# A change to a kernel

A Trainium2 kernel in raw Bass. Each change is traced through the code before it is run; then its result is given, and at the end why.

## The inputs

From the reference program:

~~~python
kernel_name = 'mk_seq_postln_d1_jaxref_r8_bf8b39'
~~~

The reference program's inputs, by name, type and shape:

~~~text
L0_attn_batch: float32 [16, 256, 128]
L0_attn_Wq: float32 [128, 128]
L0_attn_Wk: float32 [128, 128]
L0_attn_Wv: float32 [128, 128]
L0_attn_Wo: float32 [128, 128]
L0_attn_omega: float32 [128, 64]
L0_attn_W1: float32 [128, 512]
L0_attn_b1: float32 [512]
L0_attn_W2: float32 [512, 128]
L0_attn_b2: float32 [128]
L0_attn_gamma: float32 [128]
L0_attn_beta: float32 [128]
L0_ffn_router_w1: float32 [128, 128]
L0_ffn_router_w2: float32 [128, 16]
L0_ffn_w1: float32 [16, 128, 256]
L0_ffn_w2: float32 [16, 128, 256]
L0_ffn_w3: float32 [16, 256, 128]
~~~

## The kernel

This version passes the check below. Parts that the changes do not touch are left out, as marked.

~~~python
from contextlib import ExitStack
import concourse.bass as bass
from concourse import mybir
ALU = mybir.AluOpType
ACT = mybir.ActivationFunctionType
AX = mybir.AxisListType
F32 = mybir.dt.float32
F32R = mybir.dt.float32r
BF16 = mybir.dt.bfloat16
I32 = mybir.dt.int32
U32 = mybir.dt.uint32
ds = bass.ds
P = 128
INNER_EPS = 1e6
FEAT_EPS = 1e-6
LN_EPS = 1e-5
WEIGHT_EPS = 1e-9
EXP_MAX = 1e38
def post_ln_block(nc, x, Wq, Wk, Wv, Wo, omega, W1, b1, W2, b2, gamma, beta,
                  router_w1, router_w2, w1, w2, w3, out):
    B, S, D = x.shape
    M, DH = omega.shape
    H = D // DH
    FF = W1.shape[1]
    FC = FF // P
    E, _, EF = w1.shape
    EC = EF // P
    HID = router_w1.shape[1]
    T = S // P
    CAP = 2 * S // E
    G = B * E // P
    BG = B // G
    EQ = P // CAP
    CH = E // EQ
    SLOTS = E * CAP
    ES = B * CAP
    NP = 3
    NF = 2 * H
    assert D == P and M == P and T == 2 and H == 2 and S == 256 and HID == P
    assert SLOTS == 512 and ES == 512 and B % 2 == 0 and E % EQ == 0 and G == 2
    SCALE = float(DH) ** -0.25
    FEAT_SCALE = float(M) ** -0.5
    with ExitStack() as ctx:
        early = ctx.enter_context(ExitStack())
        def sb(name, shape, dt=F32, stack=ctx):
            return stack.enter_context(nc.sbuf_tensor(name, shape, dt))
        def eb(name, shape, dt=F32):
            return sb(name, shape, dt, early)
        def sem(name):
            return ctx.enter_context(nc.semaphore(name))
        bank = [ctx.enter_context(nc.psum_tensor(f"bank{n}", [P, 2, 512], F32)) for n in range(4)]
        def ps(n):
            return bank[n // 2][:, n % 2, :]
# ... lines 54 to 59 left out
        iota_i = sb("iota_i", [P, S], I32)
        iota = sb("iota", [P, S])
        tok_i = sb("tok_i", [P, T], I32)
        tok = sb("tok", [P, T])
# ... lines 64 to 87 left out
        r3 = sb("r3", [P, G, E, CAP], BF16)
        slot_tok = sb("slot_tok", [P, B * CH])
        slot_w = sb("slot_w", [P, B // EQ, E])
        wgv = [sb(f"wgv{m}", [P, 2, 2, EF]) for m in range(2)]
# ... lines 92 to 145 left out
        inputs.close()
        y_all = sb("y_all", [P, CH, B // EQ, EQ, NP, D], BF16)
        xg_end = sb("xg_end", [P, 2 * T * SLOTS + 2 * E * B * CAP - B * CH * NP * D // 2])
        wh = [sb(f"wh{k}", [P, 2, EF], F32R) for k in range(2)]
        wl = [sb(f"wl{k}", [P, 2, EF], F32R) for k in range(2)]
# ... lines 151 to 154 left out
        hm = [sb(f"hm{k}", [P, EC, ES]) for k in range(2)]
        ys = [sb(f"ys{k}", [P, B // EQ, D]) for k in range(2)]
        rest = [sb(f"rest{k}", [P, B // EQ, D]) for k in range(2)]
        parts = [sb(f"parts{j}", [P, B // EQ, NP, D], BF16) for j in range(EQ)]
        onehot = sb("onehot", [P, B, CH, S], BF16)
        y3 = [sb(f"y3{j}", [P, T, D]) for j in range(4)]
        minus_mean = [sb(f"minus_mean{j}", [P, T]) for j in range(4)]
# ... lines 162 to 192 left out
        s_g = sem("s_g"); s_xgh = sem("s_xgh"); s_xgl = sem("s_xgl")
        s_ewgv = [sem(f"s_ewgv{m}") for m in range(2)]; s_ewdn = [sem(f"s_ewdn{m}") for m in range(2)]
        s_wh = sem("s_wh"); s_wl = sem("s_wl")
        s_gv0 = sem("s_gv0"); s_gv1 = sem("s_gv1"); s_sg0 = sem("s_sg0"); s_sg1 = sem("s_sg1")
        s_h0 = sem("s_h0"); s_h1a = sem("s_h1a"); s_h1 = sem("s_h1"); s_yp = sem("s_yp"); s_ys = sem("s_ys")
        s_b1 = sem("s_b1"); s_r1 = sem("s_r1"); s_b2 = sem("s_b2"); s_b3 = sem("s_b3")
        s_perm = [sem(f"s_perm{j}") for j in range(EQ)]
        s_onehot = sem("s_onehot"); s_c = sem("s_c"); s_y3 = sem("s_y3"); s_st3 = sem("s_st3")
        s_mv3 = sem("s_mv3"); s_ve3 = sem("s_ve3"); s_rstd3 = sem("s_rstd3"); s_fin = sem("s_fin")
        s_mean3 = sem("s_mean3"); s_centred = sem("s_centred")
        s_out = [sem(f"s_out{j}") for j in range(4)]
        def after(eng, s, n):
            if isinstance(n, int) and n < 0:
                return
            eng.wait_ge(s, n + 1)
        def live(n, count):
            return not isinstance(n, int) or 0 <= n < count
        def pipeline(eng, body, count, before, behind, turn=2, lo=4):
            hi = (count - before) // turn * turn
            for i in range(-before, lo):
                body(i, i // turn, i % turn)
            with eng.Fori(lo // turn, hi // turn) as h:
                for k in range(turn):
                    body(h * turn + k, h, k)
            for i in range(hi, count + behind):
                body(i, i // turn, i % turn)
        AHEAD = 2
        block = ctx.enter_context(nc.Block())
        @block.sync
        def _(sp):
            x_t = x.rearrange("b (t p) d -> b p t d", p=P)
            def fixed(n):
                return n if isinstance(n, int) else sp.snap(n)
            for h in range(H):
                sp.dma_start(om_raw[:, h, :], omega).then_inc(s_ld_feat, 16)
            sp.dma_start(w_raw[:, 0, :], Wq).then_inc(s_ld_feat, 16)
            sp.dma_start(w_raw[:, 1, :], Wk).then_inc(s_ld_feat, 16)
            sp.dma_start(wf1[:], W1).then_inc(s_ld_f1, 16)
            with nc.allow_non_contiguous_dma(reason="bias and scale vectors as columns"):
                sp.dma_start(b1c[:], b1.rearrange("(c p) -> p c", p=P)).then_inc(s_ld_f1, 16)
                sp.dma_start(gam[:], gamma.rearrange("(p a) -> p a", a=1)).then_inc(s_ld_f1, 16)
# ... lines 234 to 237 left out
            def load_gate_value(e, m):
                e = ds(fixed(e), 2)
                for n, w in enumerate((w1, w2)):
                    sp.dma_start(wgv[m][:, :, n, :], w[e].rearrange("e d f -> d e f")).then_inc(s_ewgv[m], 16)
            def load_down(e, m):
                sp.dma_start(wdn[m][:].rearrange("p e c d -> p (e c) d"),
                             w3[ds(fixed(e), 2)].rearrange("e (c p) d -> p (e c) d", p=P)).then_inc(s_ewdn[m], 16)
            def loads(i, k):
                after(sp, s_xt, i - 2)
                sp.dma_start(xs[k][:], x[ds(i, 1)].rearrange("b (t p) d -> p (b t) d", p=P)).then_inc(s_xs[k], 16)
            def rows(b):
                after(sp, s_lgs, b)
                row = b % BG * E
                sp.dma_start(lg[row:row + E, b // BG, :], lgs[b % 2][:]).then_inc(s_lst[b % 2], 16)
# ... lines 252 to 260 left out
            def regroup(c, j):
                chunk, done = ds(fixed(c + 0), 1), fixed(c * EQ + (j + 1))
                sp.wait_ge(s_b3, done)
                for r in range(EQ):
                    sp.dma_start(y_all[CAP * j:CAP * (j + 1), chunk, :, r, :, :].rearrange("p c q n d -> p (c q) (n d)"),
                                 parts[j][CAP * r:CAP * (r + 1), :, :, :].rearrange("p q n d -> p q (n d)")).then_inc(s_perm[j], 16)
            def reload(c, m):
                def free(s, e, load, m):
                    if isinstance(e, int) and e + EQ >= E:
                        return
                    done = fixed(e + 2)
                    sp.wait_ge(s, done)
                    load(e + EQ, m)
                free(s_wl, c * EQ + (2 * m + 2), load_gate_value, 1 - m)
                free(s_yp, c * EQ + 2 * m, load_down, m)
            def turn(c):
                for j in range(EQ):
                    if j % 2 == 0:
                        reload(c, j // 2)
                    regroup(c, j)
            sp.wait_ge(s_wl, 2)
            load_gate_value(EQ, 0)
            with sp.Fori(0, CH - 2) as c:
                turn(c)
            for c in range(CH - 2, CH):
                turn(c)
            with sp.Fori(0, B // 4) as h:
                for j in range(4):
                    b, done = sp.snap(h * 4 + j), sp.snap(h * 4 + (j + 1))
                    sp.wait_ge(s_fin, done)
                    sp.dma_start(out[ds(b, 1)].rearrange("b (t p) d -> p (b t) d", p=P), outs[j][:]).then_inc(s_out[j], 16)
            for j in range(4):
                sp.wait_ge(s_out[j], 16 * (B // 4))
        @block.gpsimd
        def _(pool):
# ... lines 296 to 301 left out
            for k in range(2):
                pool.memset(vs[k][:, :, :, D:D + 1], 1.0).then_inc(s_const, 1)
            pool.iota(iota_i[:], pattern=[[1, S]], base=0, channel_multiplier=0).then_inc(s_const, 1)
            pool.iota(tok_i[:], pattern=[[P, T]], base=0, channel_multiplier=1).then_inc(s_const, 1)
            pool.wait_ge(s_const, 10)
            pool.affine_select(out=ident[:], in_=ident[:], compare_op=ALU.not_equal, fill=1.0,
# ... lines 308 to 310 left out
            def inv_std(i, s_var, s_eps, s_done, q, eps):
                after(pool, s_var, i)
                pool.tensor_tensor(ve[q][:], mv[q][:, :, 1], eps[:], ALU.add).then_inc(s_eps, 1)
                after(pool, s_eps, i)
                pool.tensor_tensor(rstd[q][:], ve[q][:], minus_half[:], ALU.pow).then_inc(s_done, 1)
            def layer(i, h, k):
                if live(i, B):
                    if isinstance(i, int) and i == 0:
                        pool.wait_ge(s_ld_f2, 16 * (1 + T))
                        pool.wait_ge(s_x_all, 16 * T)
                    after(pool, s_y2, i - 2)
                    pool.tensor_tensor(resid[k][:].unsqueeze(1), x_all[:, ds(i, 1), :],
                                       b2r[:].rearrange("p t d -> p (t d)").unsqueeze(1), ALU.add).then_inc(s_resid, 1)
                if live(i - 2, B):
                    n = i - 2
                    after(pool, s_x2, n)
                    pool.tensor_copy(x2_all[:, ds(n, 1), :],
                                     x2s[k][:].rearrange("p t d -> p (t d)").unsqueeze(1)).then_inc(s_x2cp, 1)
                if live(i, B):
                    after(pool, s_zhat, i - 1)
                    inv_std(i, s_mv, s_ve, s_rstd, 2, inner_eps)
                if live(i - 1, B):
                    after(pool, s_x2, i - 3)
                    inv_std(i - 1, s_mv2, s_ve2, s_rstd2, 1 - k, ln_eps)
            pipeline(pool, layer, B, 2, 2)
            def gather(i, h, j):
                k = j % 2
                if live(i + 1, B):
                    after(pool, s_x2h, i + 1)
                    after(pool, s_g, i - 1)
                    pool.tensor_tensor(x2l[1 - k][:].rearrange("p t d -> p (t d)").unsqueeze(1), x2_all[:, ds(i + 1, 1), :],
                                       x2h[1 - k][:].bitcast(F32).rearrange("p t d -> p (t d)").unsqueeze(1),
                                       ALU.subtract).then_inc(s_x2l, 1)
            pipeline(pool, gather, B, 1, 0, 4)
            def expert(e, h, j):
                k = j % 2
                if live(e, E):
                    after(pool, s_wh, e)
                    after(pool, s_gv1, e - 2)
                    pool.tensor_tensor(wl[k][:], wgv[j // 2][:, j % 2], wh[k][:].bitcast(F32), ALU.subtract).then_inc(s_wl, 1)
            pipeline(pool, expert, E, 0, 0, EQ)
            def scatter(i, h, j):
                if live(i, B):
                    after(pool, s_mv3, i)
                    after(pool, s_fin, i - 4)
                    pool.tensor_tensor(minus_mean[j][:], mv[j][:, :, 0], minus_one[:], ALU.mult).then_inc(s_mean3, 1)
                    inv_std(i, s_mv3, s_ve3, s_rstd3, j, ln_eps)
            pipeline(pool, scatter, B, 0, 0, 4)
        @block.scalar
        def _(act):
# ... lines 361 to 369 left out
            act.dma_start(rw2[:], router_w2).then_inc(s_ld_r, 16)
            def high_part(j, k):
                act.activation(wh[k][:], wgv[j // 2][:, j % 2], ACT.Copy).then_inc(s_wh, 1)
            def exps(t):
                for f in range(NF):
                    n = t * NF + f
                    op = act.activation(feat[:, n, :], ps(t)[:, f * M:(f + 1) * M], ACT.Exp, bias=negmax[:, n:n + 1])
                op.then_inc((s_exp0, s_exp)[t], 1)
            def layer(i, h, k):
# ... lines 379 to 392 left out
                    act.activation(vs[1 - k][:, :, :, 0:D], ps(6).rearrange("p (t h d) -> p t h d", t=T, h=H),
                                   ACT.Copy).then_inc(s_vs, 1)
                if live(i, B):
                    after(act, s_sc, i)
                    act.activation(cross[:].rearrange("p h s -> p (h s)"), ps(5)[:, 0:H * P], ACT.Copy).then_inc(s_cross, 1)
                if live(i - 3, B):
                    after(act, s_hid, i - 3)
                    after(act, s_silu, i - 4)
                    act.activation(enz[:], ps(6)[:, 0:S], ACT.Exp, scale=-1.0).then_inc(s_enz, 1)
                    act.activation(z[:], ps(6)[:, 0:S], ACT.Copy).then_inc(s_z, 1)
                if live(i - 1, B):
                    if isinstance(i, int) and i == 1:
                        act.wait_ge(s_f1_ev, 3)
                    for c in range(FC):
                        if c % 2 == 0:
                            after(act, (s_f1a, s_f1b)[c // 2], i - 1)
                        op = act.activation(reluT[:, c, :], ps(2 + c // 2)[:, c % 2 * S:(c % 2 + 1) * S], ACT.Relu,
                                            bias=b1s[:, c:c + 1])
                    op.then_inc(s_relu, 1)
                if live(i + 1, B):
                    after(act, s_negmax, i + 1)
                    for t in range(T):
                        exps(t)
                if live(i + 2, B):
                    after(act, s_xt, i + 2)
                    act.activation(xT_h[:], ps(0)[:, 0:S], ACT.Copy).then_inc(s_xTh, 1)
                if live(i - 4, B):
                    after(act, s_lgp, i - 4)
                    if not isinstance(i, int) or i >= 6:
                        act.wait_ge(s_lst[k], h * 16 - 32)
                    act.activation(lgs[k][:], ps(6)[0:E, 0:S], ACT.Copy).then_inc(s_lgs, 1)
                if isinstance(i, int) and i == B - 1:
                    row_exps(0)
            def row_exps(g):
                act.wait_ge(s_top[g], 1)
                act.activation(lg[:, g, :], lg[:, g, :], ACT.Exp, bias=nmx[:, g:g + 1],
                               accum_out=ssum[:, g:g + 1]).then_inc(s_texp, 1)
            pipeline(act, layer, B, 2, 4, lo=6)
            def gather(i, h, j):
                k = j % 2
                if live(i + 1, B):
                    after(act, s_bc, i + 1)
                    after(act, s_hot, i - 1)
                    act.activation(tokens[1 - k][:], ps(1 - k), ACT.Copy).then_inc(s_tokens, 1)
                if live(i - 1, B):
                    after(act, s_g, i - 1)
                    act.activation(xg[:, :, 0, ds(i - 1, 1), :].rearrange("p e b c -> p (e b) c"),
                                   ps(2 + (j - 1) % 4).rearrange("p (e c) -> p e c", e=E), ACT.Copy).then_inc(s_xgh, 1)
                if live(i + 1, B):
                    after(act, s_g, i - 1)
                    act.activation(x2h[1 - k][:].rearrange("p t d -> p (t d)").unsqueeze(1), x2_all[:, ds(i + 1, 1), :],
                                   ACT.Copy).then_inc(s_x2h, 1)
                if isinstance(i, int) and i == AHEAD - 1:
                    row_exps(1)
                    for e in range(2):
                        act.wait_ge(s_ewgv[0], 32)
                        high_part(e, e)
            act.wait_ge(s_x2cp, B)
            pipeline(act, gather, B, 1, 1, 4)
            def expert(e, h, j):
                k = j % 2
                if live(e - 1, E):
                    after(act, s_gv0, e - 1)
                    after(act, s_h0, e - 2)
                    act.activation(sg[:, 0, :], ps(0), ACT.Silu).then_inc(s_sg0, 1)
                if live(e, E) and not (isinstance(e, int) and e < 2):
                    act.wait_ge(s_ewgv[j // 2], h * 32 + 32)
                    after(act, s_gv1, e - 2)
                    high_part(j, k)
                if live(e - 3, E):
                    after(act, s_r1, e - 3)
                    act.activation(parts[(j - 3) % EQ][:, :, 1, :], rest[1 - k][:], ACT.Copy).then_inc(s_b2, 1)
                if live(e - 1, E):
                    after(act, s_gv1, e - 1)
                    after(act, s_h1, e - 2)
                    act.activation(sg[:, 1, :], ps(2), ACT.Silu).then_inc(s_sg1, 1)
                if live(e - 2, E):
                    if isinstance(e, int) and e == 2:
                        act.wait_ge(s_maps, 2)
                    after(act, s_yp, e - 2)
                    after(act, s_r1, e - 4)
                    for q in range(B // EQ):
                        op = act.activation(ys[k][:, q, :], ps(4 + k)[:, q * D:(q + 1) * D], ACT.Copy,
                                            scale=slot_w[:, q, ds(e - 2, 1)])
                    op.then_inc(s_ys, 1)
                    after(act, s_ys, e - 2)
                    at = (j - 2) % EQ
                    if not isinstance(e, int) or e >= EQ + 2:
                        act.wait_ge(s_perm[at], h * (16 * EQ) - (16 * EQ if j < 2 else 0))
                    act.activation(parts[at][:, :, 0, :], ys[k][:], ACT.Copy).then_inc(s_b1, 1)
            act.activation(silu_in[:], ln_eps[:], ACT.Silu)
            pipeline(act, expert, E, 0, 3, EQ, lo=2 * EQ)
            def scatter(i, h, j):
                if live(i, B):
                    after(act, s_mean3, i)
                    if not isinstance(i, int) or i >= 4:
                        act.wait_ge(s_out[j], h * 16)
                    for t in range(T):
                        op = act.activation(outs[j][:, t, :], y3[j][:, t, :], ACT.Identity, bias=minus_mean[j][:, t:t + 1])
                    op.then_inc(s_centred, 1)
                    after(act, s_centred, i)
                    after(act, s_rstd3, i)
                    for t in range(T):
                        op = act.activation(outs[j][:, t, :], outs[j][:, t, :], ACT.Copy, scale=rstd[j][:, t:t + 1])
                    op.then_inc(s_fin, 1)
            pipeline(act, scatter, B, 0, 0, 4)
        @block.vector
        def _(dve):
            dve.wait_ge(s_const, 12)
            dve.tensor_reduce(m4[:], ident[:].rearrange("p (q j) -> p j q", j=EQ), AX.X, ALU.add).then_inc(s_sel, 1)
            dve.tensor_reduce(r32[:], ident[:].rearrange("p (q j) -> p q j", j=EQ), AX.X, ALU.add).then_inc(s_sel, 1)
            dve.tensor_reduce(m16[:], ident[:].rearrange("p (b e) -> p e b", e=E), AX.X, ALU.add).then_inc(s_sel, 1)
            dve.tensor_reduce(b8[:], ident[:].rearrange("p (b e) -> p b e", e=E), AX.X, ALU.add).then_inc(s_sel, 1)
            dve.tensor_copy(iota[:], iota_i[:]).then_inc(s_sel, 1)
            dve.tensor_copy(tok[:], tok_i[:]).then_inc(s_sel, 1)
            dve.tensor_reduce(re[:].rearrange("p (q e) -> p q e", e=E), ident[:].rearrange("p (q r e) -> p q e r", r=EQ, e=E),
                              AX.X, ALU.add).then_inc(s_sel, 1)
            dve.wait_ge(s_sel, 7)
            dve.tensor_reduce(q4[:], b8[:].rearrange("p (q r) -> p r q", r=EQ), AX.X, ALU.add).then_inc(s_sel, 1)
            for g in range(G):
                dve.tensor_copy(lb[:, g * BG:(g + 1) * BG, :], b8[:].unsqueeze(2).to_broadcast([P, BG, P])).then_inc(s_sel, 1)
            dve.wait_ge(s_prep_pe, 1)
            dve.tensor_copy(wT[:, 0:2].rearrange("p n d -> p (n d)"), ps(7)[:, 0:2 * D]).then_inc(s_prep_ev, 1)
            dve.tensor_copy(omT[:], ps(7)[:, 2 * D:2 * D + M]).then_inc(s_prep_ev, 1)
            dve.wait_ge(s_vo_pe, 1)
            dve.tensor_copy(wT[:, 2], ps(3)[:, 0:D]).then_inc(s_vo_ev, 1)
            dve.wait_ge(s_prep_pe, 2)
            def split(n, h, w_part):
                return w_part[:].rearrange("p (n h m) -> p n h m", n=n, h=H)[:, :, h, :]
            for h in range(H):
                dve.tensor_scalar(split(2, h, wfeat_h), ps(1 + h)[:, 0:2 * M].rearrange("p (n m) -> p n m", n=2), SCALE, None,
                                  ALU.mult).then_inc(s_prep_ev, 1)
            dve.wait_ge(s_prep_ev, 2 + H)
            for h in range(H):
                dve.scalar_tensor_tensor(split(2, h, wfeat_l), ps(1 + h)[:, 0:2 * M].rearrange("p (n m) -> p n m", n=2), SCALE,
                                         split(2, h, wfeat_h).bitcast(F32), ALU.mult, ALU.subtract).then_inc(s_prep_ev, 1)
            dve.wait_ge(s_vo_pe, 2)
            for h in range(H):
                dve.tensor_copy(wvo_h[:, h * D:(h + 1) * D], ps(4 + h)[:, 0:D]).then_inc(s_vo_ev, 1)
            dve.wait_ge(s_vo_ev, 1 + H)
            for h in range(H):
                dve.tensor_tensor(wvo_l[:, h * D:(h + 1) * D], ps(4 + h)[:, 0:D], wvo_h[:, h * D:(h + 1) * D].bitcast(F32),
                                  ALU.subtract).then_inc(s_vo_ev, 1)
            def ffn_weights():
                dve.wait_ge(s_ld_f1, 16 * 4)
                dve.tensor_scalar(wf1_h[:], wf1[:], gam[:], None, ALU.mult).then_inc(s_f1_ev, 1)
                dve.wait_ge(s_f1_ev, 1)
                dve.scalar_tensor_tensor(wf1_l[:], wf1[:], gam[:], wf1_h[:].bitcast(F32), ALU.mult, ALU.subtract)\
                   .then_inc(s_f1_ev, 1)
                dve.wait_ge(s_f1_pe, 1)
                dve.tensor_tensor(b1s[:], ps(7)[:, 0:FC], b1c[:], ALU.add).then_inc(s_f1_ev, 1)
            def sums(src, q, s_stats):
                for t in range(T):
                    op = dve.bn_stats(stats[q][:, t, :], src[:, t, :])
                op.then_inc(s_stats, 1)
            def moments(sums_at, q, s_done):
                for t in range(T):
                    op = dve.bn_aggr(mv[q][:, t, :], stats[sums_at][:, t, :])
                op.then_inc(s_done, 1)
            def normalise(dst, src, q, s_done):
                for t in range(T):
                    op = dve.tensor_scalar(dst[:, t, :], src[:, t, :], mv[q][:, t, 0:1], rstd[q][:, t:t + 1],
                                           ALU.subtract, ALU.mult)
                op.then_inc(s_done, 1)
            def hidden_silu(i, k):
                if live(i - 4, B):
                    after(dve, s_enz, i - 4)
                    dve.tensor_scalar(enz1[:], enz[:], EXP_MAX, 1.0, ALU.min, ALU.add).then_inc(s_enz1, 1)
                    after(dve, s_enz1, i - 4)
                    dve.reciprocal(sigm[:], enz1[:]).then_inc(s_sigm, 1)
                    after(dve, s_sigm, i - 4)
                    after(dve, s_z, i - 4)
                    after(dve, s_lgp, i - 5)
                    dve.tensor_tensor(silu[:], z[:], sigm[:], ALU.mult).then_inc(s_silu, 1)
            def low_zT(i, k):
                if live(i - 1, B):
                    after(dve, s_zTh, i - 1)
                    dve.tensor_tensor(zT_l[:], ps(7)[:, 0:S], zT_h[:].bitcast(F32), ALU.subtract).then_inc(s_zTl, 1)
            def output(i, k):
                if live(i - 2, B):
                    after(dve, s_rstd2, i - 2)
                    after(dve, s_x2t, i - 4)
                    after(dve, s_x2cp, i - 4)
                    normalise(x2s[k], y2[k], k, s_x2)
            def layer(i, h, k):
                if live(i, B):
                    hidden_silu(i, k)
                    low_zT(i, k)
                else:
                    low_zT(i, k)
                    output(i, k)
# ... lines 584 to 603 left out
                if live(i, B):
                    after(dve, s_av, i)
                    av = bank[2][:, :, 0:H * (D + 1)].rearrange("p t (h d) -> p t h d", h=H)
                    dve.tensor_scalar(den[:].unsqueeze(3), av[:, :, :, D:D + 1], FEAT_EPS, None, ALU.add).then_inc(s_den, 1)
                    after(dve, s_den, i)
                    dve.reciprocal(rden[:], den[:]).then_inc(s_rden, 1)
                    after(dve, s_rden, i)
                    if isinstance(i, int) and i == 0:
                        dve.wait_ge(s_x_all, 16 * T)
                    for t in range(T):
                        op = dve.scalar_tensor_tensor(y1[:, t:t + 1, :], av[:, t:t + 1, 0, 0:D], rden[:, t, 0:1],
                                                      x_all[:, ds(i, 1), t * D:(t + 1) * D], ALU.mult, ALU.add)
                    op.then_inc(s_y1, 1)
                    after(dve, s_y1, i)
# ... lines 618 to 623 left out
                if live(i + 2, B):
                    after(dve, s_xTh, i + 2)
                    if live(i, B):
                        after(dve, s_st, i)
                    dve.tensor_tensor(xT_l[:], ps(0)[:, 0:S], xT_h[:].bitcast(F32), ALU.subtract).then_inc(s_xTl, 1)
                elif live(i, B):
                    dve.wait_ge(s_st, i + 1)
# ... lines 631 to 646 left out
                if live(i - 1, B):
                    moments(0, 1 - k, s_mv2)
                if isinstance(i, int) and i == -1:
                    ffn_weights()
                if isinstance(i, int) and i == B - 2:
                    row_maximum(0)
                if isinstance(i, int) and i == B:
                    top_tokens(0, 1)
            done = [0] * G
            def step(g, ins):
                done[g] += 1
                ins.then_inc(s_top[g], 1)
                dve.wait_ge(s_top[g], done[g])
            def row_maximum(g):
                for k in range(2):
                    dve.wait_ge(s_lst[k], 16 * (g + 1) * (BG // 2))
                step(g, dve.tensor_reduce(nmx[:, g:g + 1], lg[:, g, :], AX.X, ALU.max, negate=True))
            def row_softmax(g):
                dve.wait_ge(s_texp, g + 1)
                step(g, dve.reciprocal(rsum[:, g:g + 1], ssum[:, g:g + 1]))
                step(g, dve.tensor_scalar(lg[:, g, :], lg[:, g, :], rsum[:, g:g + 1], None, ALU.mult))
            def top_tokens(g, r):
                top = val[:, g, 8 * r:8 * r + 8]
                step(g, dve.max(top, lg[:, g, :]))
                step(g, dve.max_index(idx[:, g, 8 * r:8 * r + 8], top, lg[:, g, :]))
                if r < CAP // 8 - 1:
                    step(g, dve.match_replace(lg[:, g, :], top, lg[:, g, :], -1.0))
            def gather_list(g):
                step(g, dve.tensor_copy(idxf[:, g], idx[:, g]))
                dve.tensor_tensor(r3[:, g], idxf[:, g].unsqueeze(1).to_broadcast([P, E, CAP]),
                                  m16[:].unsqueeze(2).to_broadcast([P, E, CAP]), ALU.mult).then_inc(s_lists, 1)
            def slot_lists(g):
                step(g, dve.tensor_reduce(wsum[:, g:g + 1], val[:, g], AX.X, ALU.add))
                step(g, dve.tensor_scalar(wsum[:, g:g + 1], wsum[:, g:g + 1], WEIGHT_EPS, None, ALU.add))
                step(g, dve.reciprocal(wrec[:, g:g + 1], wsum[:, g:g + 1]))
                step(g, dve.tensor_scalar(wgt[:, g], val[:, g], wrec[:, g:g + 1], None, ALU.mult))
                dve.tensor_tensor(idx4[:, g], idxf[:, g].unsqueeze(1).to_broadcast([P, EQ, CAP]),
                                  m4[:].unsqueeze(2).to_broadcast([P, EQ, CAP]), ALU.mult)
                dve.tensor_tensor(wgt4[:, g], wgt[:, g].unsqueeze(1).to_broadcast([P, EQ, CAP]),
                                  q4[:].unsqueeze(2).to_broadcast([P, EQ, CAP]), ALU.mult).then_inc(s_tpe, 1)
            pipeline(dve, layer, B, 2, 3)
            for r in range(2, CAP // 8):
                top_tokens(0, r)
            gather_list(0)
            def gather(i, h, j):
                k = j % 2
                if live(i, B):
                    after(dve, s_tokens, i)
                    after(dve, s_g, i - 2)
                    for t in range(T):
                        op = dve.tensor_scalar(hot[k][:, t, :], tokens[k][:], tok[:, t:t + 1], None, ALU.is_equal)
                    op.then_inc(s_hot, 1)
                if live(i - 2, B):
                    after(dve, s_xgh, i - 2)
                    row = ds(i - 2, 1)
                    dve.tensor_tensor(xg[:, :, 1, row, :].rearrange("p e b c -> p (e b) c"),
                                      ps(2 + (j - 2) % 4).rearrange("p (e c) -> p e c", e=E),
                                      xg[:, :, 0, row, :].rearrange("p e b c -> p (e b) c").bitcast(F32),
                                      ALU.subtract).then_inc(s_xgl, 1)
                if isinstance(i, int) and i == 0:
                    slot_lists(0)
                if isinstance(i, int) and i == AHEAD - 1:
                    row_maximum(1)
                    row_softmax(1)
                    for r in range(CAP // 8):
                        top_tokens(1, r)
                    gather_list(1)
            pipeline(dve, gather, B, 0, 2, 4)
            slot_lists(1)
            def expert(e, h, j):
                k = j % 2
                if live(e, E):
                    after(dve, s_yp, e - 2)
                    after(dve, s_sg0, e)
                    dve.tensor_tensor(hm[k][:, 0, :], sg[:, 0, :], ps(1), ALU.mult).then_inc(s_h0, 1)
                    after(dve, s_sg1, e)
                    for cols, s in ((slice(0, ES // 2), s_h1a), (slice(ES // 2, ES), s_h1)):
                        dve.tensor_tensor(hm[k][:, 1, cols], sg[:, 1, cols], ps(3)[:, cols], ALU.mult).then_inc(s, 1)
                if isinstance(e, int) and e == 1:
                    dve.wait_ge(s_tpe, G + 1)
                    dve.tensor_copy(slot_tok[:], ps(6)[:, 0:B * CH]).then_inc(s_maps, 1)
                    dve.tensor_copy(slot_w[:].rearrange("p q e -> p (q e)"), ps(7)[:, 0:B // EQ * E]).then_inc(s_maps, 1)
                    dve.wait_ge(s_maps, 1)
                if live(e - 1, B):
                    for c in range(CH):
                        op = dve.tensor_scalar(onehot[:, ds(e - 1, 1), c, :], iota[:].unsqueeze(1),
                                               slot_tok[:, ds(e * CH + (c - CH), 1)], None, ALU.is_equal)
                    op.then_inc(s_onehot, 1)
                if live(e - 1, E):
                    after(dve, s_b1, e - 1)
                    after(dve, s_b3, e - 3)
                    dve.tensor_tensor(rest[1 - k][:], ys[1 - k][:], parts[(j - 1) % EQ][:, :, 0, :], ALU.subtract).then_inc(s_r1, 1)
                if live(e - 2, E):
                    after(dve, s_b2, e - 2)
                    dve.tensor_tensor(parts[(j - 2) % EQ][:, :, 2, :], rest[k][:], parts[(j - 2) % EQ][:, :, 1, :], ALU.subtract).then_inc(s_b3, 1)
            pipeline(dve, expert, E, 0, 2, EQ)
            def scatter(i, h, j):
                if live(i, B):
                    after(dve, s_c, i)
                    after(dve, s_centred, i - 4)
                    after(dve, s_st3, i - 1)
                    dve.tensor_tensor(y3[j][:], bank[j][:, :, 0:D], x2_all[:, ds(i, 1), :].rearrange("p a (t d) -> p (a t) d", t=T),
                                      ALU.add).then_inc(s_y3, 1)
                elif live(i - 1, B):
                    dve.wait_ge(s_st3, i)
                if live(i - 1, B):
                    moments((j - 1) % 2, (j - 1) % 4, s_mv3)
                if live(i, B):
                    after(dve, s_y3, i)
                    after(dve, s_mean3, i - 4)
                    after(dve, s_ve3, i - 4)
                    sums(y3[j], j % 2, s_st3)
            pipeline(dve, scatter, B, 0, 1, 4)
        @block.tensor
        def _(pe):
            pe.wait_ge(s_const, 12)
            pe.wait_ge(s_ld_feat, 16 * (2 + H))
            for n in range(2):
                pe.transpose(ps(7)[:, n * D:(n + 1) * D], w_raw[:, n, :], ident[:])
            pe.transpose(ps(7)[:, 2 * D:2 * D + M], om_raw[:].rearrange("p h d -> p (h d)"), ident[:]).then_inc(s_prep_pe, 1)
            pe.wait_ge(s_ld_vo, 16 * 2)
            pe.transpose(ps(3)[:, 0:D], w_raw[:, 2, :], ident[:]).then_inc(s_vo_pe, 1)
            def transposes(dst, src, s):
                for t in range(T):
                    op = pe.transpose(dst[:, t * P:(t + 1) * P], src[:, t, :], ident[:])
                op.then_inc(s, 1)
            pe.wait_ge(s_xs[0], 16)
            transposes(ps(0), xs[0], s_xt)
            pe.wait_ge(s_prep_ev, 2)
            for n in range(2):
                for h in range(H):
                    head = slice(h * DH, (h + 1) * DH)
                    op = pe.matmul(ps(1 + h)[:, n * M:(n + 1) * M], wT[head, n, :], omT[head, :], start=True, stop=True)
            op.then_inc(s_prep_pe, 1)
            pe.wait_ge(s_vo_ev, 1)
            for h in range(H):
                head = slice(h * DH, (h + 1) * DH)
                op = pe.matmul(ps(4 + h)[:, 0:D], wT[head, 2, :], wo[head, :], start=True, stop=True)
            op.then_inc(s_vo_pe, 1)
            def features(i):
                after(pe, s_exp, i)
                for f in range(NF):
                    for t in range(T):
                        op = pe.transpose(ps(2 + f // 2)[:, f % 2 * S + t * P:f % 2 * S + (t + 1) * P],
                                          feat[:, t * NF + f, :], ident[:])
                    if f % 2:
                        op.then_inc((s_ft0, s_ft1)[f // 2], 1)
            def project(i):
                if not live(i - 1, B) and i == 0:
                    pe.wait_ge(s_prep_ev, 2 + 2 * H)
                    pe.wait_ge(s_vo_ev, 1 + 2 * H)
                after(pe, s_xTl, i)
                after(pe, s_exp, i - 1)
                after(pe, s_z, i - 5)
                after(pe, s_lgs, i - 6)
                for t in range(T):
                    tile = slice(t * P, (t + 1) * P)
                    for n, (part, wf, wvo) in enumerate(((xT_l, wfeat_h, wvo_h), (xT_h, wfeat_h, wvo_h), (xT_h, wfeat_l, wvo_l))):
                        flags = dict(start=(n == 0), stop=(n == 2))
                        op = pe.matmul(ps(t), part[:, tile], wf[:], **flags)
# ... lines 807 to 810 left out
            def qk(i):
                after(pe, s_feat, i)
                after(pe, s_x2T, i - 3)
                after(pe, s_y, i - 1)
                for h in range(H):
                    q, kf = featT[:, h, :], featT[:, H + h, :]
                    for t in range(T):
                        tile = slice(t * P, (t + 1) * P)
                        pe.matmul(ps(4)[:, (h * T + t) * P:(h * T + t + 1) * P], kf[:, tile], q[:, tile], start=True, stop=True)
                    op = pe.matmul(ps(5)[:, h * P:(h + 1) * P], kf[:, 0:P], q[:, P:S], start=True, stop=True)
                op.then_inc(s_sc, 1)
            def attend(i, k):
                after(pe, s_diag, i)
                after(pe, s_cross, i)
                after(pe, s_vs, i)
                w = D + 1
                for h in range(H):
                    pe.matmul(ps(4)[:, h * w:(h + 1) * w], diag[:, h * T, :], vs[k][:, 0, h, :], start=True, stop=True)
                for h in range(H):
                    to = ps(5)[:, h * w:(h + 1) * w]
                    pe.matmul(to, cross[:, h, :], vs[k][:, 0, h, :], start=True, stop=False)
                    op = pe.matmul(to, diag[:, h * T + 1, :], vs[k][:, 1, h, :], start=False, stop=True)
                op.then_inc(s_av, 1)
            def ffn_up(i):
                if isinstance(i, int) and i == 0:
                    pe.wait_ge(s_f1_ev, 3)
                after(pe, s_zTl, i)
                for c in range(FC):
                    to, cols = ps(2 + c // 2)[:, c % 2 * S:(c % 2 + 1) * S], slice(c * P, (c + 1) * P)
                    pe.matmul(to, wf1_h[:, cols], zT_l[:], start=True, stop=False)
                    pe.matmul(to, wf1_h[:, cols], zT_h[:], start=False, stop=False)
                    op = pe.matmul(to, wf1_l[:, cols], zT_h[:], start=False, stop=True)
                    if c % 2:
                        op.then_inc((s_f1a, s_f1b)[c // 2], 1)
            def ffn_down(i, t):
                for c in range(FC):
                    op = pe.matmul(ps(7)[:, t * D:(t + 1) * D], reluT[:, c, t * P:(t + 1) * P], wf2[:, c, :],
                                   start=(c == 0), stop=(c == FC - 1))
                if t == T - 1:
                    op.then_inc(s_f2, 1)
            def layer(i, h, k):
# ... lines 852 to 866 left out
                if live(i - 3, B):
                    if isinstance(i, int) and i == 3:
                        pe.wait_ge(s_ld_r, 16 * 2)
                    after(pe, s_x2T, i - 3)
                    if live(i + 1, B):
                        after(pe, s_vs, i + 1)
                    else:
                        after(pe, s_lgs, i - 5)
                    pe.matmul(ps(6)[:, 0:S], rw1[:], x2T[:], start=True, stop=True).then_inc(s_hid, 1)
# ... lines 876 to 879 left out
                if live(i - 4, B):
                    after(pe, s_silu, i - 4)
                    if live(i - 3, B):
                        after(pe, s_z, i - 3)
                    else:
                        after(pe, s_lgs, i - 5)
                    pe.matmul(ps(6)[0:E, 0:S], rw2[:], silu[:], start=True, stop=True).then_inc(s_lgp, 1)
                if live(i - 1, B):
                    if isinstance(i, int) and i == 1:
                        pe.wait_ge(s_ld_f2, 16 * (1 + T))
                    after(pe, s_relu, i - 1)
                    ffn_down(i - 1, 0)
                    ffn_down(i - 1, 1)
                if live(i + 2, B):
                    if isinstance(i, int):
                        pe.wait_ge(s_xs[k], 16 * (h + 2))
                    else:
                        pe.wait_ge(s_xs[k], h * 16 + 32)
                    if live(i + 1, B):
                        after(pe, s_exp0, i + 1)
                    transposes(ps(0), xs[k], s_xt)
                if isinstance(i, int) and i == -1:
                    pe.wait_ge(s_ld_f1, 16 * 4)
                    for c in range(FC):
                        op = pe.matmul(ps(7)[:, c:c + 1], wf1[:, c * P:(c + 1) * P], bet[:], start=True, stop=True)
                    op.then_inc(s_f1_pe, 1)
            pipeline(pe, layer, B, 1, 4, lo=6)
            pe.wait_ge(s_lists, 1)
            def gather(i, h, j):
                k = j % 2
                if live(i + 2, B):
                    n = i + 2
                    after(pe, s_tokens, i)
                    g = n // BG
                    pe.matmul(ps(k), lb[:, ds(n, 1), :].rearrange("p a m -> p (a m)"),
                              r3[:, ds(g, 1)].rearrange("p a e c -> p (a e c)"), start=True, stop=True).then_inc(s_bc, 1)
                if live(i, B):
                    after(pe, s_hot, i)
                    after(pe, s_x2l, i)
                    after(pe, s_xgl, i - 4)
                    for t in range(T):
                        for part in (x2l, x2h):
                            op = pe.matmul(ps(2 + j), part[k][:, t, :], hot[k][:, t, :],
                                           start=(t == 0 and part is x2l), stop=(t == T - 1 and part is x2h))
                    op.then_inc(s_g, 1)
                if isinstance(i, int) and i == AHEAD:
                    pe.wait_ge(s_lists, G)
            pipeline(pe, gather, B, 2, 0, 4)
            def expert(e, h, j):
                k = j % 2
                def gate_value(c, s):
                    xh, xl = (xg[:, ds(e, 1), n].rearrange("p a b c -> p (a b c)") for n in range(2))
                    for n in range(2):
                        wide = slice(c * P, (c + 1) * P)
                        to = ps(2 * c + n)
                        pe.matmul(to, wl[k][:, n, wide], xh, start=True, stop=False)
                        pe.matmul(to, wh[k][:, n, wide], xl, start=False, stop=False)
                        op = pe.matmul(to, wh[k][:, n, wide], xh, start=False, stop=True)
                    op.then_inc(s, 1)
# ... lines 939 to 942 left out
                if live(e - 1, E):
                    after(pe, s_h1a, e - 1)
                    after(pe, s_ys, e - 3)
                    pe.wait_ge(s_ewdn[(j - 1) % EQ // 2], h * 16 + (16 if j else 0))
                    for q in range(B // EQ):
                        if q == B // EQ // 2:
# ... lines 949 to 953 left out
                if live(e, E):
                    gate_value(1, s_gv1)
                if isinstance(e, int) and e == 1:
                    pe.wait_ge(s_tpe, G)
                    for g in range(G):
# ... lines 959 to 962 left out
            pe.wait_ge(s_xgl, B)
            pipeline(pe, expert, E, 0, 1, EQ)
            y_flat = y_all[:].rearrange("p c q r n d -> p c (q r) n d")
            def scatter(i, chunks):
                for t in range(T):
                    for c in chunks:
                        for n in reversed(range(NP)):
                            op = pe.matmul(bank[i % 4][:, t, 0:D], onehot[:, i, c, t * P:(t + 1) * P],
                                           y_flat[:, c, i, n, :],
                                           start=(c == 0 and n == NP - 1), stop=(c == CH - 1 and n == 0))
                if CH - 1 in chunks:
                    op.then_inc(s_c, 1)
            pe.wait_ge(s_onehot, B)
            pe.wait_ge(s_h1, E)
            pe.wait_ge(s_ys, E)
            for chunks in (range(CH - 1), range(CH - 1, CH)):
                for j in range(EQ):
                    pe.wait_ge(s_perm[j], 16 * EQ * len(chunks) if 0 in chunks else 16 * EQ * CH)
                for i in range(4):
                    scatter(i, chunks)
            for i in range(4, B):
                after(pe, s_y3, i - 4)
                scatter(i, range(CH))
_INS = ['L0_attn_batch', 'L0_attn_Wq', 'L0_attn_Wk', 'L0_attn_Wv', 'L0_attn_Wo', 'L0_attn_omega', 'L0_attn_W1',
        'L0_attn_b1', 'L0_attn_W2', 'L0_attn_b2', 'L0_attn_gamma', 'L0_attn_beta', 'L0_ffn_router_w1',
        'L0_ffn_router_w2', 'L0_ffn_w1', 'L0_ffn_w2', 'L0_ffn_w3']
def kernel(**inputs):
# ... lines 990 to 995 left out
    for name in _INS:
        a = _np.ascontiguousarray(inputs[name])
        arrays[f"in_{name}_dram"] = a
        args.append(nc.dram_tensor(f"in_{name}_dram", a.shape, _mybir.dt.from_np(a.dtype), kind="ExternalInput").ap())
    shape = inputs['L0_attn_batch'].shape
    res = nc.dram_tensor("out_0_dram", shape, _mybir.dt.float32, kind="ExternalOutput").ap()
# ... lines 1002 to 1005 left out
~~~

## The check

Each version is built for the chip and then run in the instruction-level simulator with its race detector on. The run must end, and the outputs must be finite and agree with the reference within bounds. A version can fail by a data race, a semaphore race, a deadlock, NaN or inf, wrong values, a read of memory that it has not written, or a refusal by the build. The simulator fills memory that was never written with NaN and refuses most reads of bytes that still belong to an earlier tile. The race detector takes semaphore waits and drains, with what follows from them, as order. Queue order serves between TensorE's matmuls and transposes, except in the row-tile case below; on another engine it does not order a compute instruction's write after an earlier compute instruction's read, whatever the distance. It also counts as data races, when nothing orders them, two engines on one PSUM bank and 32-partition quadrant, reads included; two matmuls from different row tiles of one tiling mode into one bank and quadrant; and two Pool instructions in which different Q7 cores both read or both write the same 16 partitions, the cores being counted from each operand's start partition. A wait on an engine's compute instruction covers its earlier compute instructions. Most reads of SBUF or PSUM bytes last written under another tensor's name are refused, padding included.

## Change 1, to the kernel above

~~~diff
--- before.py
+++ after.py
@@ -455,10 +455,6 @@
                     after(act, s_gv0, e - 1)
                     after(act, s_h0, e - 2)
                     act.activation(sg[:, 0, :], ps(0), ACT.Silu).then_inc(s_sg0, 1)
-                if live(e, E) and not (isinstance(e, int) and e < 2):
-                    act.wait_ge(s_ewgv[j // 2], h * 32 + 32)
-                    after(act, s_gv1, e - 2)
-                    high_part(j, k)
                 if live(e - 3, E):
                     after(act, s_r1, e - 3)
                     act.activation(parts[(j - 3) % EQ][:, :, 1, :], rest[1 - k][:], ACT.Copy).then_inc(s_b2, 1)
@@ -475,13 +471,19 @@
                         op = act.activation(ys[k][:, q, :], ps(4 + k)[:, q * D:(q + 1) * D], ACT.Copy,
                                             scale=slot_w[:, q, ds(e - 2, 1)])
                     op.then_inc(s_ys, 1)
+                if live(e + 1, E) and not (isinstance(e, int) and e + 1 < 2):
+                    turn = h + (j + 1) // EQ
+                    act.wait_ge(s_ewgv[(j + 1) % EQ // 2], turn * 32 + 32)
+                    after(act, s_gv1, e - 1)
+                    high_part((j + 1) % EQ, 1 - k)
+                if live(e - 2, E):
                     after(act, s_ys, e - 2)
                     at = (j - 2) % EQ
                     if not isinstance(e, int) or e >= EQ + 2:
                         act.wait_ge(s_perm[at], h * (16 * EQ) - (16 * EQ if j < 2 else 0))
                     act.activation(parts[at][:, :, 0, :], ys[k][:], ACT.Copy).then_inc(s_b1, 1)
             act.activation(silu_in[:], ln_eps[:], ACT.Silu)
-            pipeline(act, expert, E, 0, 3, EQ, lo=2 * EQ)
+            pipeline(act, expert, E, 1, 3, EQ, lo=2 * EQ)
             def scatter(i, h, j):
                 if live(i, B):
                     after(act, s_mean3, i)
@@ -727,18 +729,26 @@
                     dve.tensor_copy(slot_tok[:], ps(6)[:, 0:B * CH]).then_inc(s_maps, 1)
                     dve.tensor_copy(slot_w[:].rearrange("p q e -> p (q e)"), ps(7)[:, 0:B // EQ * E]).then_inc(s_maps, 1)
                     dve.wait_ge(s_maps, 1)
-                if live(e - 1, B):
-                    for c in range(CH):
-                        op = dve.tensor_scalar(onehot[:, ds(e - 1, 1), c, :], iota[:].unsqueeze(1),
-                                               slot_tok[:, ds(e * CH + (c - CH), 1)], None, ALU.is_equal)
-                    op.then_inc(s_onehot, 1)
-                if live(e - 1, E):
-                    after(dve, s_b1, e - 1)
-                    after(dve, s_b3, e - 3)
-                    dve.tensor_tensor(rest[1 - k][:], ys[1 - k][:], parts[(j - 1) % EQ][:, :, 0, :], ALU.subtract).then_inc(s_r1, 1)
-                if live(e - 2, E):
-                    after(dve, s_b2, e - 2)
-                    dve.tensor_tensor(parts[(j - 2) % EQ][:, :, 2, :], rest[k][:], parts[(j - 2) % EQ][:, :, 1, :], ALU.subtract).then_inc(s_b3, 1)
+                def maps():
+                    if live(e - 1, B):
+                        for c in range(CH):
+                            op = dve.tensor_scalar(onehot[:, ds(e - 1, 1), c, :], iota[:].unsqueeze(1),
+                                                   slot_tok[:, ds(e * CH + (c - CH), 1)], None, ALU.is_equal)
+                        op.then_inc(s_onehot, 1)
+                def split():
+                    if live(e - 1, E):
+                        after(dve, s_b1, e - 1)
+                        after(dve, s_b3, e - 3)
+                        dve.tensor_tensor(rest[1 - k][:], ys[1 - k][:], parts[(j - 1) % EQ][:, :, 0, :], ALU.subtract).then_inc(s_r1, 1)
+                    if live(e - 2, E):
+                        after(dve, s_b2, e - 2)
+                        dve.tensor_tensor(parts[(j - 2) % EQ][:, :, 2, :], rest[k][:], parts[(j - 2) % EQ][:, :, 1, :], ALU.subtract).then_inc(s_b3, 1)
+                if live(e, E):
+                    maps()
+                    split()
+                else:
+                    split()
+                    maps()
             pipeline(dve, expert, E, 0, 2, EQ)
             def scatter(i, h, j):
                 if live(i, B):
~~~

### Trace

1. The diff, hunk by hunk.
- Act `expert`: the block that waits on `s_ewgv` and `s_gv1` and calls `high_part(j, k)` leaves its place between `sg0` and the `parts[..., 1, :]` copy.
- Act `expert`: a block for expert e+1 enters between the `ys` copies and the `b1` copy. It touches `wh[1 - k]`, `wgv`, `s_ewgv`, `s_gv1`, `s_wh` and a local `turn`. The `live(e - 2, E)` block is cut in two around it.
- Act `pipeline` call: `before` goes from 0 to 1, with `lo=2 * EQ` kept.
- DVE `expert`: the one-hot code becomes `maps()` and the rest/parts code becomes `split()`. Where `live(e, E)` fails, `split()` runs first.

2. Constants. `SLOTS = E*CAP = 512` with `ES = B*CAP = 512` gives B = E. `G = 2` gives B*E = 256, so B = E = 16, CAP = 32, EQ = 4 and CH = 4.

3. Trips of the Act pipeline. `hi = (16 - 1) // 4 * 4 = 12`. Python bodies run for e = -1..7, `Fori(2, 3)` covers e = 8..11, and Python bodies run for e = 12..18. Previously the loop covered 8..15. Does any expert drop out or come twice? -1..18 is contiguous. In the loop `live` is always true: e+1 reaches 12 and e-3 starts at 5, both inside 0..15. After the loop e is an int, so e = 15 gives `live(16, 16)` false. `before=1` is what keeps e+1 inside range when B-style bounds are not tested at run time.

4. First trips of the moved block. At e = -1, h = -1 and j = 3; `live(0, E)` holds but `e + 1 < 2` excludes it, and every other block of that body is dead. At e = 0 the same exclusion holds. Experts 0 and 1 come from `high_part(e, e)` in `gather`. At e = 1, j = 1, k = 1: `turn = 0`, the wait is `s_ewgv[1] >= 32`, then `s_gv1 >= 1`, then `high_part(2, 0)`. The old e = 2 body gave exactly that.

5. Index of the semaphore value on a wrap. At e = 3, j = 3: `turn = 0 + 1`, `(4 % 4) // 2 = 0`, the wait is `s_ewgv[0] >= 64`, and `high_part(0, 0)` reads `wgv[0][:, 0]` for expert 4. In the loop, e = 11: `turn = h + 1 = 3`, wait 128 on `s_ewgv[0]`. That semaphore gets 32 per load, for experts 0, 4, 8, 12, so 128 is exactly reached. At e = 14, j = 2, h = 3: wait `s_ewgv[1] >= 128`, loads 2, 6, 10, 14, also reached. The initial loads partly sit in omitted lines; the required values are the same as before for every expert. `turn * 32 + 32` is an expression of the same kind as `e * CH + (c - CH)`, and `turn` is local to `expert`.

6. Can `high_part` overwrite a `wh` half in use? Expert e+1 writes `wh[1 - k]`, the half of expert e-1. `after(act, s_gv1, e - 1)` waits for the last `gate_value` of expert e-1, and TensorE completes matmuls in program order per the Trainium skill's TensorE page. The Pool read of that `wh` half makes `wl(e-1)`, which these matmuls consume; the PE wait on it is in omitted lines 939-942, untouched, and the old block leant on the identical relation. Nothing new is exposed.

7. Can SP overwrite `wgv` before the later-placed read, or can a wait on `s_ewgv` be met by a mixture? `reload` loads the half only after `s_wl` reaches e+2: load 8 into `wgv[0]` needs `s_wl >= 6`. `wl(5)` follows `wh(5)`, so Act's reads and its waits for 64 came first. There is one pair of DMAs in flight per semaphore, and the wait asks for the full 32 of the pair, which is what the DMA page demands.

8. Deadlock, Act against PE and DVE. The new order at body e is sg0(e-1), b2(e-3), sg1(e-1), ys(e-2), wh(e+1), b1(e-2). The wait for gv1(e-1) is already made by sg1(e-1). Does ys(e-2) need wh(e+1)? It needs yp(e-2), made in PE body e-1, which uses h1a(e-2), ys(e-4) and a `wdn` load. `h1a(e-2)` needs sg1(e-2), in Act body e-1. On DVE, hm(e-2) sits behind rest(e-3), which needs b1(e-3), also Act body e-1. `wh(e)` was issued in body e-1, so PE body e can start; b1(e-2) follows wh(e+1) without any circle unless the load for e+1 depends on b1(e-2).

9. That load. Load x = 4c+8 stands in SP order behind `s_b3 >= 4c + 2`, that is b3(x-7), and behind `s_wl >= x - 2`, that is wl(x-3). Act needs it in body x-1, before b1(x-3). b3(x-7) needs b2(x-7) from Act body x-4; wl(x-3) needs wh(x-3) from Act body x-4 and gv1(x-5). For x = 4c+6, the preceding turn ends with b3(x-7) as well. With x = 12: b3(5), b2(5) in body 8, the load used in body 11. The `s_yp` waits between are at most for yp(x-7), which is earlier still. All are behind Act's position, so no cycle.

10. `s_perm` wait before b1(e-2): it needs regroup of expert e-6, which stands behind `s_wl` of at most e-2 and `s_yp` of at most e-4. Those are complete or under way when Act stands there. Its value uses h and j, unchanged by `before`: for e = 8, h = 2, j = 0, at = 2, 128 - 64 = 64, one regroup of expert 2.

11. Body e = 2: `s_maps >= 2` now precedes wh(3). `s_maps` needs hm(1), from sg0(1) and sg1(1) earlier in this Act body, and `s_tpe` from PE body 1. PE body 1 needs wh(1) and h1a(0) only, as printed; omitted lines 959-962 hold the rest. wh(3) serves PE body 3. It closes.

12. Does the split `live(e - 2, E)` block keep its own order? `after(act, s_ys, e - 2)` still stands before the copy reading `ys[k]`, and `ys` is still guarded by r1(e-4). For e = 16 and 17 the halves both run and the middle block is dead.

13. DVE. For e = 0..15 `maps(); split()` is the old order. At e = 16: rest(15), b3(14), then onehot[15]. At e = 17: b3(15), with `maps` dead since `live(16, B)` fails. `split` shadows the outer weight helper only inside `expert`, whose calls take no arguments and follow the definition. The closures run at once, so e, j, k are current.

14. Who consumes onehot[15]? PE waits `s_onehot >= B`, 16 increments, still given. `onehot` and `slot_tok` do not overlap what `split` touches. rest(15) waits b1(15), issued in Act body 17, whose own needs are r1(14), yp(15), ys(15), r1(13) and an `s_perm` value; none needs onehot[15], and PE reaches that wait only after its expert phase. No wait elsewhere uses a DVE semaphore as cover for onehot[15].

15. Weighing. No fault was found. The riskiest new access is the write of `wh[1 - k]` one body earlier, closed by `after(act, s_gv1, e - 1)`; the riskiest wait is `s_ewgv` on the wrap, closed by `turn = h + (j + 1) // EQ`. The remaining doubt lies in the omitted PE lines. The forecast is that this version passes.

Verdict before the run: it passes the check (chance of passing: 93 in 100).

### Result

The version passed the check.

## Why change 1 passed

A near version deadlocked:

~~~text
DeadlockException: Deadlock detected!
simulate(): machine quiescent with 17 timeline(s) still parked — deadlock:
  core 0 I-1613: parked on SemWait { wait: SyncWait { sync_type: semaphore, id: 183, ant_name: Some("s_ewgv0"), wait_mode: sem_ge_reg, wait_value: None, wait_reg: Some("Activation_tmp_1610") }, receive_overhead_ns: 4 }
  core 0 I-2680: parked on SemWait { wait: SyncWait { sync_type: semaphore, id: 198, ant_name: Some("s_b1"), wait_mode: sem_ge_reg, wait_value: None, wait_reg: Some("DVE_tmp_2551") }, receive_overhead_ns: 11 }
[cut]
~~~

From that version to this one:

~~~diff
--- before.py
+++ after.py
@@ -484,5 +484,5 @@
                     act.activation(parts[at][:, :, 0, :], ys[k][:], ACT.Copy).then_inc(s_b1, 1)
             act.activation(silu_in[:], ln_eps[:], ACT.Silu)
-            pipeline(act, expert, E, 0, 3, EQ, lo=2 * EQ)
+            pipeline(act, expert, E, 1, 3, EQ, lo=2 * EQ)
             def scatter(i, h, j):
                 if live(i, B):
~~~

The riskiest spot is the end of the Act expert loop. The moved block reaches `e + 1`, but `live` returns true for any `n` that is not an int, so in the near version's `Fori` body it filters nothing. Only `hi = (count - before) // turn * turn` bounds the loop. That rule is in the kernel code.

With `before` 1, `hi` is 12. The hardware loop covers e = 8 to 11 and 12 to 18 run as Python ints, where `live(16, 16)` is false at e = 15. The largest wait on `s_ewgv[0]` is 128, met by the four gate/value loads that start at experts 0, 4, 8 and 12, at 32 each.

With `before` 0, `hi` is 16 and the loop covers 8 to 15. At e = 15, h = 3 and j = 3, so `turn` is 4 and the wait is 4 * 32 + 32 = 160 on `s_ewgv[0]`, which never passes 128. The message fits: the Activation register wait I-1613 is parked on `s_ewgv0`. DVE's I-2680 is parked on `s_b1`, likely for b1(13), which that Act body would issue after the wait. The register values are not printed, and the rest of the message is cut.

In the passing version the new write of `wh[1 - k]` follows `after(act, s_gv1, e - 1)`, the last matmuls of expert e-1 that use that half.

The trace in hindsight. The forecast was right. Step 3 decided it, with the value 128 from step 5: "`before=1` is what keeps e+1 inside range".

Step 8 is false in "hm(e-2) sits behind rest(e-3), which needs b1(e-3)". DVE body e-3 ends with rest(e-4) and b3(e-5), so hm(e-2) sits behind rest(e-4), needing b1(e-4) from Act body e-2. The absence of a cycle stands.

Step 11 is false in "needs wh(1) and h1a(0) only, as printed". PE body 1 also prints a wait for `s_ewdn[0]` at 16 and one for `s_tpe` at G, while its `s_wl` wait is not printed.

Steps 5, 6 and 11 lean partly on left-out lines. The pass settles the doubt about the omitted PE lines for the simulator.

To carry over. When a block in a software-pipelined body is moved to work on item e+1, and its `live` test cannot filter inside the hardware loop, check that the `before` margin ends that loop early enough, and compute the last trip's semaphore value against all the increments that exist.
